# A change to a kernel

A Trainium2 kernel in raw Bass. Each change is traced through the code before it is run; then its result is given, and at the end why.

## The inputs

From the reference program:

~~~python
kernel_name = 'mk_seq_preln_d1_jaxref_r8_549cf1'
_drawn_inputs = setup_inputs
def setup_inputs(seed: int=0):
    np.random.seed(seed)
    _w = jnp.asarray
    def _L0_attn_setup():
        import jax, jax.numpy as jnp
        import numpy as np
        EPS = 1e-05
        HEADS = 16
        DIM_HEAD = 64
        SCALE = DIM_HEAD ** (-0.5)
        def _layernorm(x, g, b):
            mu = jnp.mean(x, axis=-1, keepdims=True)
            var = jnp.var(x, axis=-1, keepdims=True)
            return (x - mu) * jax.lax.rsqrt(var + EPS) * g + b
        key = jax.random.key(seed)
        ks = jax.random.split(key, 4)
        b, n, dim = (2, 256, 128)
        inner = HEADS * DIM_HEAD
        x = jax.random.normal(ks[0], (b, n, dim), dtype=jnp.float32)
        Wq = jax.random.normal(ks[1], (dim, inner), dtype=jnp.float32) * dim ** (-0.5)
        Wkv = jax.random.normal(ks[2], (dim, 2 * DIM_HEAD), dtype=jnp.float32) * dim ** (-0.5)
        Wo = jax.random.normal(ks[3], (inner, dim), dtype=jnp.float32) * inner ** (-0.5)
        return {'x': x, 'ln1_g': jnp.ones((dim,), jnp.float32), 'ln1_b': jnp.zeros((dim,), jnp.float32), 'Wq': Wq, 'Wkv': Wkv, 'Wo': Wo, 'ln2_g': jnp.ones((dim,), jnp.float32), 'ln2_b': jnp.zeros((dim,), jnp.float32)}
    _L0_attn_in = _L0_attn_setup()
    def _L0_ffn_setup():
        import jax, jax.numpy as jnp
        import numpy as np
        H = 128
        F = 512
        E = 8
        TOP_K = 2
        B, S = (1, 256)
        key = jax.random.key(seed)
        k0, k1, k2, k3 = jax.random.split(key, 4)
        hidden_states = jax.random.normal(k0, (B, S, H), dtype=jnp.float32)
        gate_w = jax.random.normal(k1, (E, H), dtype=jnp.float32) * 0.02
        gate_up_w = jax.random.normal(k2, (E, 2 * F, H), dtype=jnp.float32) * 0.02
        down_w = jax.random.normal(k3, (E, H, F), dtype=jnp.float32) * 0.02
        return {'hidden_states': hidden_states, 'gate_w': gate_w, 'gate_up_w': gate_up_w, 'down_w': down_w}
    _L0_ffn_in = _L0_ffn_setup()
    _d = {'L0_attn_x': _L0_attn_in['x'], 'L0_attn_ln1_g': _L0_attn_in['ln1_g'], 'L0_attn_ln1_b': _L0_attn_in['ln1_b'], 'L0_attn_Wq': _L0_attn_in['Wq'], 'L0_attn_Wkv': _L0_attn_in['Wkv'], 'L0_attn_Wo': _L0_attn_in['Wo'], 'L0_attn_ln2_g': _L0_attn_in['ln2_g'], 'L0_attn_ln2_b': _L0_attn_in['ln2_b'], 'L0_ffn_gate_w': _L0_ffn_in['gate_w'], 'L0_ffn_gate_up_w': _L0_ffn_in['gate_up_w'], 'L0_ffn_down_w': _L0_ffn_in['down_w']}
    _x0 = _d['L0_attn_x']
    _d['L0_attn_x'] = jax.random.normal(jax.random.fold_in(jax.random.key(seed), 1), (4, 512, 128), dtype=_x0.dtype)
    del _x0
    return _d
def setup_inputs(seed=0):
    import zlib
    import numpy as np
    out = dict(_drawn_inputs(seed))
    spreads = {'L0_attn_ln1_g': (1.0, 0.2),
     'L0_attn_ln1_b': (0.0, 0.1),
     'L0_attn_ln2_g': (1.0, 0.2),
     'L0_attn_ln2_b': (0.0, 0.1)}
    factors = {'L0_ffn_gate_w': 8.0, 'L0_ffn_gate_up_w': 8.0, 'L0_ffn_down_w': 8.0}
    for name, (base, spread) in spreads.items():
        noise = np.random.default_rng([zlib.crc32(name.encode()), seed]).standard_normal(out[name].shape)
        drawn = base * np.exp(spread * noise) if base else spread * noise
        out[name] = jnp.asarray(drawn.astype(out[name].dtype))
    for name, factor in factors.items():
        out[name] = (out[name] * factor).astype(out[name].dtype)
    return out
~~~

## The kernel

This version passes the check below. Parts that the changes do not touch are left out, as marked.

~~~python
from contextlib import ExitStack
import concourse.bass as bass
from concourse import mybir
F32 = mybir.dt.float32
F32R = mybir.dt.float32r
U32 = mybir.dt.uint32
ALU = mybir.AluOpType
ACT = mybir.ActivationFunctionType
AX_X = mybir.AxisListType.X
P = 128
HEADS = 16
DH = 64
EPS = 1e-5
UH = 8
UP = UH // 2
JT = 4
TOP_K = 2
Q_SLOTS = 10
SUM_SLOTS = 6
RAW_SLOTS = 5
SPREAD = 32
LOW_ROW = 32
def attention_schedule(units):
    slots, lead = UH * JT, MAX_LEAD
    placed = []
    def place(slot, order, kind, u, a):
        placed.append((slot, order, (kind, u, a)))
    for n, kind in enumerate(IN_STEPS):
        place(FIRST_V_AT if kind in ("V", "VC") else -1000 + n, 4, kind, 0, 0)
        for b in range(1, units // 2):
            place(2 * slots * (b - 1) + IN_AT[n] + (LATER if b == 1 else 0), 4, kind, b, 0)
    for b in range(units // 2 - 1):
        at, lag = (AFTER_AT, 2) if b < units // 2 - 2 else (LATE_AFTER_AT, 0.25)
        for n, kind in enumerate(AFTER_STEPS):
            place(2 * slots * (b + 1) + at[n], 4, kind, b, 0)
        for n in range(TOP_K * JT if b < units // 2 - 2 else EARLY_SENDS):
            place(2 * slots * (b + 1) + at[AFTER_STEPS.index("PLACE")] + lag * n, 4.5, "SEND", b, n)
    for pair in range(units * UP):
        u, p = divmod(pair, UP)
        at = (-30, -11, *FIRST_Q_AT)[pair] if pair < 4 else 8 * pair - 19 - lead
        place(at, 3, "Q", u, p)
        place(at + 1, 3, "QHI", u, p)
        place(-8 if pair == 1 else at + 1, 4, "QLO", u, p)
        for jt in range(JT):
            place(8 * pair + PV_AT[jt], 2, "PV", u, p * JT + jt)
        place(8 * pair + PV_AT[-1] + 1, 1, "RAW", u, p)
    for n in range(units * slots):
        u, a = divmod(n, slots)
        place(n, 0, "EXP", u, a)
        place(n - 15 if n < 12 else (n - 12) // 2 if n < 32 else n - 16 - lead, 1, "MAX", u, a)
    for n, (head, _) in enumerate(shifts(units)):
        place(FIRST_SHIFT_AT[n] if n < 2 else JT * head - lead + 1, 3, "SHIFT", n, 0)
    for u in range(units):
        after = slots * (u + 1)
        if u < units - 1:
            place(after + SUM_AT[0], 5, "SUM", u, 0)
            place(after + SUM_AT[1], 5, "SUM", u, 1)
            for n, kind in enumerate(RECIP_STEPS):
# ... lines 59 to 65 stand in the diff
            for n, (kind, a) in enumerate(LAST_STEPS):
                place(after + LAST_SUM_AT[1] + 1, 9 + n, kind, u, a)
    return [step for _, _, step in sorted(placed, key=lambda entry: entry[:2])]
MAX_LEAD = 6
IN_STEPS = ("STAT0", "APPLY0", "XT", "XL", "K", "KL", "V", "VC")
IN_AT = (5, 13, 17, 17, 21, 22, 25, 26)
# ... lines 72 to 79 stand in the diff
LAST_SUM_AT = (-7, 4)
LAST_STEPS = (("SUMS", 0), ("SPREAD", 0), ("RECIP", 0), ("GATHER", 0), ("NORM", 0), ("NORM", 1), ("OUT", 0),
              ("NORM", 2), ("OUT", 1), ("NORM", 3), ("OUT", 2), ("OUT", 3))
FIRST_Q_AT = (-3, 3)
FIRST_SHIFT_AT = (-7.5, 2)
FIRST_V_AT = 5
# ... lines 86 to 93 left out
ROW = P + 2
# ... lines 95 to 103 left out
def kernel_body(nc, x, ln1_g, ln1_b, wq, wkv, wo, ln2_g, ln2_b, gate_wT, gate_upT, downT,
                              eye, head_rows, sum_rows, low_parts, lower, out):
    NB, S, D = x.shape
    T = NB * S
    TPB = S // P
    E = gate_wT.shape[1]
    F = gate_upT.shape[2] // 2
    FC = F // P
    UNITS = NB * HEADS // UH
    PAIRS = HEADS // 2
    SCALE = float(DH) ** -0.5
    assert D == P and S == 4 * P and JT == TPB and UNITS == 2 * NB
    x_t = x.rearrange("b (p t) d -> b p t d", t=TPB)
    out_t = out.rearrange("b (p t) d -> b p t d", t=TPB)
    sorted_rows = nc.dram_tensor("sorted_rows", [(E + 1) * T, ROW], F32).ap()
# ... lines 119 to 122 left out
    for count, batches in ((LIST_TILES[0], NB - 2), (FIRST_TILES, NB - 1)):
        assert count * SLOT < TOP_K * batches * S - E * (SLOT - 1) + SLOT
    LB = NB - 1
    OLD_TILES = TOP_K * LB * S // SLOT + E - 1
    FILLS = (E + 1) * T // S
# ... lines 128 to 131 left out
    with ExitStack() as whole:
        def sb(stack, name, shape, dt=F32):
            return stack.enter_context(nc.sbuf_tensor(name, shape, dt))
        def ps(stack, name, shape):
            return stack.enter_context(nc.psum_tensor(name, shape, F32))
        def sem(name):
            return whole.enter_context(nc.semaphore(name))
# ... lines 139 to 147 left out
        yT = sb(whole, "yT", [P, S])
# ... lines 149 to 151 left out
        xr = sb(whole, "xr", [P, TOP_K, TPB, ROW])
        ids = sb(whole, "ids", [P, NB, TOP_K, TPB], U32)
        before = sb(whole, "before", [P, P])
# ... lines 155 to 184 left out
        tile_at = sb(whole, "tile_at", [P, 2, NT], U32)
        steps_more = sb(whole, "steps_more", [P, E, JS])
        steps_old = sb(whole, "steps_old", [P, E, JS])
        lengths = sb(whole, "lengths", [P, 2 * E])
        ends = sb(whole, "ends", [P, 2 * E])
# ... lines 190 to 196 stand in the diff
        headsel = sb(whole, "headsel", [P, UP, P], F32R)
        sums = sb(whole, "sums", [P, S])
        spread = sb(whole, "spread", [P, SPREAD])
        rinv = sb(whole, "rinv", [P, SPREAD])
        halves = sb(whole, "halves", [P, 2, SPREAD], F32R)
        rhl = sb(whole, "rhl", [P, S], F32R)
        raw = sb(whole, "raw", [P, RAW_SLOTS, S])
        ao = sb(whole, "ao", [P, 2, S])
        wof = sb(whole, "wof", [P, PAIRS, P])
        q_ps = ps(whole, "q_ps", [P, S])
        pv_ps = ps(whole, "pv_ps", [P, S])
        sum_ps = ps(whole, "sum_ps", [P, S])
        y_ps = ps(whole, "y_ps", [P, S])
        assert (NB - 1) % 2 == 1 and E == EXPERTS and S % SLOT == 0
# ... lines 211 to 241 left out
        w_in = [sem(f"w_in{e}") for e in range(E)]
# ... lines 243 to 253 left out
        def link_pool(pool, ins):
            ins.then_inc(pool_own, 1)
            count["pool"] += 1
            pool.wait_ge(pool_own, count["pool"])
# ... lines 258 to 270 left out
        def ln_rsqrt(pool, twice=False):
# ... lines 272 to 276 left out
            nc.gpsimd.tensor_scalar(neg_mean[:, :], moments[:, :, 0], -1.0, 1.0, ALU.mult, ALU.mult)
            link_pool(pool, nc.gpsimd.tensor_scalar(var_eps[:, :], moments[:, :, 1], scale, add, ALU.mult, ALU.add))
            link_pool(pool, nc.gpsimd.tensor_tensor(rstd[:, :], var_eps[:, :], minus_half[:, :], ALU.pow))
            nc.gpsimd.tensor_tensor(offset[:, :], neg_mean[:, :], rstd[:, :], ALU.mult).then_inc(ln_rstd, 1)
        def ln_apply(act, dst, src, tiles=range(TPB)):
            count["ln"] += 1
            act.wait_ge(ln_rstd, count["ln"])
            for t in tiles:
                last = nc.scalar.activation(dst[:, t, :], src[:, t, :], ACT.Identity, bias=offset[:, t:t + 1],
# ... lines 286 to 350 left out
        def after_gpsimd(pool, kind, b):
# ... lines 352 to 358 left out
            if kind == "YADD" and b < LB:
# ... lines 360 to 362 left out
                link_pool(pool, nc.gpsimd.tensor_tensor(z[:, :, :], z[:, :, :],
                                                        g2[:, :].unsqueeze(1).broadcast_to([P, TPB, P]), ALU.mult))
# ... lines 365 to 379 left out
        def last_norms(dve, kind, tiles, bank):
# ... lines 381 to 410 left out
            if kind == "XNORM":
# ... lines 412 to 415 left out
                for t in range(TPB):
                    last = nc.vector.tensor_scalar(xr[:, 0, t, 0:P], tiles[:, t, :], neg_mean[:, t:t + 1],
                                                   rstd[:, t:t + 1], ALU.add, ALU.mult)
                last.then_inc(x3_ready, 1)
        def after_vector(dve, kind, b, bank):
# ... lines 421 to 429 left out
            if kind == "CHOOSE0":
# ... lines 431 to 433 left out
                nc.vector.tensor_tensor(pr[:, :, :], logits, most[:, :].unsqueeze(2).broadcast_to([P, TPB, E]),
                                        ALU.subtract).then_inc(logit_less, 1)
            if kind == "CHOOSE1":
# ... lines 437 to 439 left out
                link(dve, nc.vector.tensor_tensor(pr[:, :, :], pr[:, :, :],
                                                  over[:, :].unsqueeze(2).broadcast_to([P, TPB, E]), ALU.mult))
            if kind == "CHOOSE2":
# ... lines 443 to 446 left out
                link(dve, nc.vector.tensor_tensor(eqs[:, :, :, :], eqs[:, :, :, :],
                                                  tri[:, :, :].unsqueeze(1).broadcast_to([P, TPB, E, E]), ALU.mult))
# ... lines 449 to 467 left out
            if kind == "CHOOSE5":
                link(dve, nc.vector.tensor_tensor(of_pick[:, :, :, :], pick[:, :, :, :],
                                                  pr[:, :, :].unsqueeze(1).broadcast_to([P, TOP_K, TPB, E]), ALU.mult))
# ... lines 471 to 473 left out
            if kind == "CHOOSE7":
                link(dve, nc.vector.reciprocal(over[:, :], most[:, :]))
                nc.vector.tensor_tensor(xr[:, :, :, P], share[:, :, :],
                                        over[:, :].unsqueeze(1).broadcast_to([P, TOP_K, TPB]), ALU.mult)
            if kind == "PLACE":
# ... lines 479 to 497 left out
                link(dve, nc.vector.tensor_tensor(of_pick[:, :, :, :], pick[:, :, :, :],
                                                  rank[:, :, :].unsqueeze(1).broadcast_to([P, TOP_K, TPB, E]),
                                                  ALU.mult))
# ... lines 501 to 506 left out
        def list_tiles(dve, kind, n):
# ... lines 508 to 510 left out
            if kind == "LIST0":
                link(dve, nc.vector.tensor_reduce(more[:, :], steps_more[:, :, :], AX_X, ALU.add))
                if n:
                    link(dve, nc.vector.tensor_tensor(more[:, :], more[:, :], begun[:, 0:E], ALU.subtract))
                other = more[:, :].unsqueeze(1).broadcast_to([P, E, E])
                link(dve, nc.vector.tensor_tensor(cmp[:, 0, :, :], other, tri[:, :, :], ALU.mult))
                link(dve, nc.vector.tensor_reduce(more_upto[:, :], cmp[:, 0, :, :], AX_X, ALU.add))
                link(dve, nc.vector.tensor_scalar(taken[:, :], more_upto[:, :], -1.0, float(count), ALU.mult, ALU.add))
# ... lines 519 to 521 left out
            if kind == "LIST1":
# ... lines 523 to 525 left out
                if n:
                    link(dve, nc.vector.tensor_tensor(turned_from[:, :], begun[:, 1:E + 1], begun[:, 0:E], ALU.subtract))
                    link(dve, nc.vector.tensor_tensor(more[:, :], more[:, :], turned_from[:, :], ALU.subtract))
            if kind == "LIST2":
                link(dve, nc.vector.tensor_tensor(passed[:, 0:count, 0:E], passed[:, 0:count, 0:E],
                                                  more[:, :].unsqueeze(1).broadcast_to(links), ALU.mult))
                link(dve, nc.vector.tensor_reduce(tile_j[:, 0:count], passed[:, 0:count, 0:E], AX_X, ALU.add))
                link(dve, nc.vector.tensor_tensor(tile_j[:, 0:count], places[:, 0:count], tile_j[:, 0:count], ALU.subtract))
# ... lines 534 to 537 left out
            if kind == "LIST3":
                set_list(dve, first, count)
                if n == len(LIST_TILES) - 1:
# ... lines 541 to 543 left out
                    link(dve, nc.vector.tensor_tensor(jumps[:, 0:E], starts[:, 1:E + 1], starts[:, 0:E], ALU.subtract))
                    link(dve, nc.vector.tensor_tensor(jumps[:, E:2 * E], starts[:, E + 1:2 * E + 1], starts[:, E:2 * E],
                                                      ALU.subtract))
                    link(dve, nc.vector.tensor_tensor(lengths[:, 0:E], starts[:, E:2 * E], starts[:, 0:E], ALU.subtract))
                    part_ends(dve, 0)
        def part_ends(dve, n):
            part = slice(n * E, (n + 1) * E)
            other = lengths[:, part].unsqueeze(1).broadcast_to([P, E, E])
            link(dve, nc.vector.tensor_tensor(cmp[:, n, :, :], other, tri[:, :, :], ALU.mult))
            link(dve, nc.vector.tensor_reduce(ends[:, part], cmp[:, n, :, :], AX_X, ALU.add))
            link(dve, nc.vector.tensor_tensor(ends[:, part], ends[:, part], lengths[:, part], ALU.add))
        def set_list(dve, first, count):
            link(dve, nc.vector.tensor_scalar(tile_j[:, 0:count], tile_j[:, 0:count], float(JS - 1), float(SLOT), ALU.min,
                                              ALU.mult))
            link(dve, nc.vector.scalar_tensor_tensor(out=tile_j[:, 0:count], in0=tile_e[:, 0:count], scalar=float(T),
                                                     in1=tile_j[:, 0:count], op0=ALU.mult, op1=ALU.add))
# ... lines 560 to 563 left out
        def list_rest(dve, kind):
            links = [P, REST, 2 * E]
            if kind == "LIST0":
                link(dve, nc.vector.tensor_reduce(more[:, :], steps_more[:, :, :], AX_X, ALU.add))
                link(dve, nc.vector.tensor_tensor(lengths[:, E:2 * E], more[:, :], starts[:, E:2 * E], ALU.subtract))
# ... lines 569 to 571 left out
            if kind == "LIST1":
# ... lines 573 to 575 left out
                link(dve, nc.vector.tensor_tensor(jumps[:, :], lengths[:, :], jumps[:, :], ALU.subtract))
                link(dve, nc.vector.tensor_scalar(second[:, :], tile_e[:, :], float(E) - 0.5, float(-E), ALU.is_gt, ALU.mult))
                link(dve, nc.vector.tensor_tensor(tile_e[:, :], tile_e[:, :], second[:, :], ALU.add))
            if kind == "LIST2":
                link(dve, nc.vector.tensor_tensor(passed[:, :, :], passed[:, :, :],
                                                  jumps[:, :].unsqueeze(1).broadcast_to(links), ALU.mult))
                link(dve, nc.vector.tensor_reduce(tile_j[:, :], passed[:, :, :], AX_X, ALU.add))
                link(dve, nc.vector.tensor_tensor(tile_j[:, :], places[:, :], tile_j[:, :], ALU.subtract))
                link(dve, nc.vector.tensor_tensor(tile_j[:, :], tile_j[:, :], starts[:, 0:1].broadcast_to([P, REST]),
                                                  ALU.add))
            if kind == "LIST3":
                set_list(dve, FIRST_TILES, REST)
# ... lines 588 to 595 stand in the diff
        names = """wkv_in wq_in wo_in ones_set wkv_split wq_split headsel_set
# ... lines 597 to 608 stand in the diff
        vector_heads = [h for h in range(UNITS * UH) if vector_sums(h)]
        vec_sum = sem("vec_sum")
        def sums_done(eng, heads):
            eng.wait_ge(head_sum, sum(h < heads for h in gpsimd_heads))
            if any(h < heads for h in vector_heads):
                eng.wait_ge(vec_sum, sum(h < heads for h in vector_heads))
        def tail_vector(dve, kind, u, a):
            if kind == "RECIP":
                dve.wait_ge(spread_in, 32 * (u + 1))
                link(dve, nc.vector.reciprocal(rinv[:, :], spread[:, :]))
                if u >= 1:
                    dve.wait_ge(rhl_in, 32 * u)
                link(dve, nc.vector.tensor_copy(halves[:, 0, :], rinv[:, :]))
                nc.vector.tensor_tensor(halves[:, 1, :], rinv[:, :], halves[:, 0, :].bitcast(F32),
                                        ALU.subtract).then_inc(recip_done, 1)
            if kind == "NORM":
                k = u * UP + a
# ... lines 626 to 632 stand in the diff
            if kind == "SPREAD":
                sp.wait_ge(sums_copied, u + 1)
                if u >= 1:
                    sp.wait_ge(recip_done, u)
                for half in range(2):
                    sp.dma_start(spread[half * P // 2:(half + 1) * P // 2, :],
                                 sums[half:P:32, :]).then_inc(spread_in, 16)
            if kind == "GATHER":
                sp.wait_ge(recip_done, u + 1)
                if u >= 1:
                    sp.wait_ge(norm_mm, u * UP)
                else:
                    sp.wait_ge(consts_set, 1)
                for part in range(2):
                    sp.dma_start(rhl[part * LOW_ROW:part * LOW_ROW + UH, :].bitcast(F32),
                                 halves[:, part, :].bitcast(F32)).then_inc(rhl_in, 16)
        def tail_scalar(act, kind, u, a):
            if kind == "SUMS":
                act.wait_ge(sum_mm, 2 * (u + 1))
                if u >= 1:
                    act.wait_ge(spread_in, 32 * u)
                nc.scalar.activation(sums[:, :], sum_ps[:, :], ACT.Copy).then_inc(sums_copied, 1)
            if kind == "RAW":
                k = u * UP + a
                act.wait_ge(pv_mm, k + 1)
                if k >= RAW_SLOTS:
                    act.wait_ge(ao_ready, k - RAW_SLOTS + 1)
                nc.scalar.activation(raw[:, k % RAW_SLOTS, :], pv_ps[:, :], ACT.Copy).then_inc(raw_ready, 1)
            if kind == "OUT" and (u * UP + a) % PAIRS == PAIRS - 1:
                b = (u * UP + a) // PAIRS
                act.wait_ge(out_mm, PAIRS * (b + 1))
                if b >= 1:
                    act.wait_ge(y_turned, b)
# ... lines 666 to 672 stand in the diff
                sums_done(pe, 4 * (k + 1))
                if a == 0 and u >= 1:
                    pe.wait_ge(ao_ready, u * UP)
                for i in range(4):
                    last = nc.tensor.matmul(sum_ps[32 * i:32 * i + 32, :],
                                            sumsel[:, a, :],
                                            psums[:, (4 * k + i) % SUM_SLOTS, :],
                                            start=(a == 0), stop=(a == 1), skip_group_check=True)
                last.then_inc(sum_mm, 1)
            if kind == "NORM":
                k = u * UP + a
                pe.wait_ge(rhl_in, 32 * (u + 1))
                if k >= 1:
                    pe.wait_ge(ao_ready, k)
                nc.tensor.matmul(sum_ps[:, :], headsel[:, a, :], rhl[:, :], start=True,
                                 stop=True).then_inc(norm_mm, 1)
# ... lines 689 to 706 stand in the diff
            xl = sb(att, "xl", [P, 2, S], F32R)
            wqh = sb(att, "wqh", [P, HEADS * DH], F32R)
            wql = sb(att, "wql", [P, HEADS * DH], F32R)
            gcol = sb(att, "gcol", [P, 1])
            bcol = sb(att, "bcol", [P, 1])
            xn = x3
            xnT = z[:, :, :].rearrange("p t d -> p (t d)")
            khh = sb(att, "khh", [P, 2, S], F32R)
            kly = sb(att, "kly", [P, 2, S], F32R)
            v = sb(att, "v", [P, 2, TPB, DH])
            wkh = sb(att, "wkh", [P, P], F32R)
            wkl = sb(att, "wkl", [P, P], F32R)
            wvh = sb(att, "wvh", [P, DH], F32R)
            wvl = sb(att, "wvl", [P, DH], F32R)
            less_max = sb(att, "less_max", [P, 2, 32], F32R)
# ... lines 722 to 728 stand in the diff
            wv_raw = prob[:, 1, 0, P:P + DH]
            hs_raw = raw[:, RAW_SLOTS - 1, :].rearrange("p (u n) -> p u n", n=P)
            max_ps = ps(att, "max_ps", [P, 2, S])
            s_ps = ps(att, "s_ps", [P, 2, S])
            blank_set = sem("blank_set")
# ... lines 734 to 738 left out
            block = att.enter_context(nc.Block())
            @block.sync
            def _(sp):
                sp.dma_start(x1[:, 0:TPB, :], x_t[0]).then_inc(x1_in[0], 16)
                for dst, src in ((ident[:, :], eye), (gcol[:, :], ln1_g.rearrange("(p o) -> p o", o=1)),
                                 (bcol[:, :], ln1_b.rearrange("(p o) -> p o", o=1)),
                                 (sumsel[:, :, :], sum_rows)):
                    sp.dma_start(dst, src).then_inc(consts_in, 16)
# ... lines 747 to 750 left out
                sp.dma_start(wof[:, :, :], wo.rearrange("(c p) n -> p c n", p=P)).then_inc(wo_in, 16)
                for half in range(2):
                    for part in range(2):
                        row = part * LOW_ROW + half * UH // 2
                        sp.dma_start(hs_raw[row:row + UH // 2, :, :],
                                     head_rows[half + 2 * part:P:32, :, :]).then_inc(hs_in, 16)
                for b in range(1, NB):
                    sp.dma_start(x1[:, b * TPB:(b + 1) * TPB, :], x_t[b]).then_inc(x1_in[b], 16)
                for dst, src in ((g2[:, :], ln2_g.partition_broadcast(P)), (b2[:, :], ln2_b.partition_broadcast(P)),
                                 (gw[:, :], gate_wT), (tri[:, :, :], lower)):
                    sp.dma_start(dst, src).then_inc(consts2_in, 16)
                for kind, u, a in steps:
                    tail_sync(sp, kind, u)
                    if kind == "SHIFT":
# ... lines 765 to 768 left out
                        for h in range(0, heads, 2):
                            slot = (head + h) % Q_SLOTS
                            first = (head % 4 + h) * JT
                            sp.dma_start(q_hm[DH:DH + 1, slot:slot + 2, :].bitcast(F32),
                                         mrow[first:first + 2 * JT, u % 2, :].bitcast(F32)).then_inc(mrow_in[u % 2], 16)
                        if u == 0:
                            sp.wait_ge(blank_set, 1)
                        for n in range(4 * u, min(4 * u + 4, FILLS)):
                            sp.dma_start(sorted_rows[n * S:(n + 1) * S, :].rearrange("(p r) c -> p r c", r=TPB),
# ... lines 778 to 785 stand in the diff
                    load_rows(sp, k, xs_early[:, k, :])
            @block.gpsimd
            def _(pool):
                nc.gpsimd.memset(idle_rows.bitcast(F32), 0.0).then_inc(idle_set, 1)
                nc.gpsimd.memset(minus_half[:, :], -0.5).then_inc(half_set, 1)
                pool.wait_ge(half_set, 1)
                def split(raw_ap, high, low, done):
                    link_pool(pool, nc.gpsimd.tensor_scalar(high, raw_ap, 1.0, 1.0, ALU.mult, ALU.mult))
                    nc.gpsimd.tensor_tensor(low, raw_ap, high.bitcast(F32), ALU.subtract).then_inc(done, 1)
                def set_constants(pool):
                    link_pool(pool, nc.gpsimd.memset(blank[:, :, :], 0.0))
                    nc.gpsimd.memset(blank[:, :, P + 1].bitcast(U32), NOWHERE).then_inc(blank_set, 1)
                    link_pool(pool, nc.gpsimd.memset(ones[:, :], 1.0))
                    nc.gpsimd.affine_select(out=before[:, :], in_=ones[:, :], pattern=[[1, P]],
                                            compare_op=ALU.is_gt, fill=0.0, base=0, channel_multiplier=-1)
                    nc.gpsimd.iota(ids[:, :, :, :], pattern=[[S, NB], [T, TOP_K], [1, TPB]], base=0,
# ... lines 802 to 809 left out
                for kind, u, a in steps:
                    if kind == "STAT0":
                        ln_rsqrt(pool, twice=True)
                    if kind == "STAT0" and u == 0:
                        pool.wait_ge(wkv_in, 48)
                        split(wk_raw, wkh[:, :], wkl[:, :], wkv_split)
                        split(wv_raw, wvh[:, :], wvl[:, :], wkv_split)
                        pool.wait_ge(wq_in, 16)
                        for first, end in zip(WQ_PAIRS, WQ_PAIRS[1:]):
                            part = slice(first * P, end * P)
                            split(wq_raw[:, part], wqh[:, part], wql[:, part], wq_split)
                    if kind == "Q":
                        k = u * UP + a
                        pool.wait_ge(q_hi, 2 * (k + 1))
                        slots = slice(2 * k % Q_SLOTS, 2 * k % Q_SLOTS + 2)
                        nc.gpsimd.tensor_scalar(q_hm[0:DH, slots, :], q_hl[0:DH, slots, :].bitcast(F32),
                                                1.0, 1.0, ALU.mult, ALU.mult).then_inc(q_top, 1)
                        if k == 0:
                            link_pool(pool, nc.gpsimd.memset(headsel[:, :, :].bitcast(F32), 0.0))
                            link_pool(pool, nc.gpsimd.memset(rhl[:, :].bitcast(F32), 0.0))
                            pool.wait_ge(hs_in, 64)
                            for part in range(2):
                                held = slice(part * LOW_ROW, part * LOW_ROW + UH)
                                nc.gpsimd.tensor_scalar(headsel[held, :, :], hs_raw[held, :, :], 1.0, 1.0, ALU.mult,
                                                        ALU.mult).then_inc(headsel_set, 1)
                                pool.wait_ge(headsel_set, part + 1)
                            set_constants(pool)
                    if kind == "EXP" and a % JT == JT - 1:
                        head = u * UH + a // JT
                        if not vector_sums(head):
# ... lines 840 to 842 left out
                                pool.wait_ge(head_sum, done)
                            nc.gpsimd.tensor_tensor(fold[:, :, :], prob[:, head % 4, 0:2, :],
                                                    prob[:, head % 4, 2:4, :], ALU.add).then_inc(prob_folded, 1)
                            pool.wait_ge(prob_folded, done + 1)
                            if head >= SUM_SLOTS:
# ... lines 848 to 853 stand in the diff
                                                ALU.subtract).then_inc(xl_ready, 1)
                    if (kind, u) == ("YT", 0) or (kind == "VC" and u >= 1):
                        add_offset(pool, u)
                    if kind in AFTER_STEPS:
                        after_gpsimd(pool, kind, u)
# ... lines 859 to 861 left out
            def _(dve):
                nc.vector.memset(kly[DH:DH + 1, :, :].bitcast(F32), 1.0).then_inc(ones_set, 1)
                link(dve, nc.vector.memset(less_max[:, :, :].bitcast(F32), 0.0))
                for kind, u, a in steps:
# ... lines 866 to 869 left out
                    if (kind, u) == ("APPLY0", 0):
                        dve.wait_ge(ln_rstd, 1)
                        for t in range(TPB // 2, TPB):
                            last = nc.vector.tensor_scalar(xn[:, t, :], x1[:, t, :], neg_mean[:, t:t + 1],
                                                           rstd[:, t:t + 1], ALU.add, ALU.mult)
                        last.then_inc(xn_ready, 1)
                    if kind == "XT":
# ... lines 877 to 882 left out
                        nc.vector.tensor_scalar(xnT[:, :], q_ps[:, :], gcol[:, :], bcol[:, :], ALU.mult,
                                                ALU.add).then_inc(xnT_sb, 1)
                    if kind == "XL" and b == 0:
                        dve.wait_ge(xh_ready, 1)
                        nc.vector.tensor_tensor(xl[:, 0, :], xnT[:, :], xh[:, 0, :].bitcast(F32),
                                                ALU.subtract).then_inc(xl_ready, 1)
                    if kind == "KL":
                        dve.wait_ge(kh_ready, b + 1)
                        nc.vector.tensor_tensor(kly[0:DH, b % 2, :], k_bank(b)[0:DH, :],
                                                khh[0:DH, b % 2, :].bitcast(F32),
                                                ALU.subtract).then_inc(kl_ready, 1)
                    if kind == "QLO":
                        for hd in range(2):
                            h = 2 * (u * UP + a) + hd
                            dve.wait_ge(q_hi, h + 1)
                            nc.vector.tensor_tensor(q_hl[DH:P, h % Q_SLOTS, :], q_ps[DH * hd:DH * hd + DH, :],
                                                    q_hl[0:DH, h % Q_SLOTS, :].bitcast(F32),
                                                    ALU.subtract).then_inc(q_lo, 1)
# ... lines 901 to 912 left out
                    if kind == "SHIFT":
# ... lines 914 to 918 left out
                        for n in range(P // 32):
                            part = slice(32 * n, 32 * n + 32)
                            last = nc.vector.transpose(mrow[:, u % 2, part].bitcast(F32),
                                                       less_max[part, group % 2, :].bitcast(F32))
# ... lines 923 to 939 left out
            def _(act):
                for kind, u, a in steps:
# ... lines 942 to 947 left out
                    if kind == "XT":
                        act.wait_ge(xnT_sb, b + 1)
                        if b >= 2:
                            act.wait_ge(q_mm, (b - 1) * PAIRS)
# ... lines 952 to 959 left out
                    if kind == "QHI":
                        k = u * UP + a
# ... lines 962 to 987 left out
            def _(pe):
                def product(dst, wh, wl, mh, ml, start, stop):
                    nc.tensor.matmul(dst, wh, mh, start=start, stop=False, skip_group_check=True)
                    nc.tensor.matmul(dst, wl, mh, start=False, stop=False, skip_group_check=True)
                    return nc.tensor.matmul(dst, wh, ml, start=False, stop=stop, skip_group_check=True)
                def bank_read(kind, u, a):
                    if kind in AFTER_STEPS:
                        return after_bank_read(kind, u)
                    return {"XT": (xnT_sb, u + 1), "K": (kl_ready, u + 1), "V": (v_ready, u + 1),
                            "Q": (q_lo, 2 * (u * UP + a + 1))}[kind]
                def keep_busy(times):
                    for _ in range(times):
                        nc.tensor.matmul(y_ps[:, :], idle_rows[:, 0:P], idle_rows, start=True, stop=True)
# ... lines 1001 to 1004 left out
                for kind, u, a in steps:
# ... lines 1006 to 1029 left out
                    if kind == "Q":
                        c = (u * UP + a) % PAIRS
                        if u * UP + a in WQ_PAIRS[:-1]:
# ... lines 1033 to 1049 left out
                    if kind == "EXP":
# ... lines 1051 to 1059 left out
                        if a % (2 * JT) == 0:
                            pe.wait_ge(q_top, u * UP + i // 2 + 1)
# ... lines 1062 to 1064 left out
                        slot = k // JT % Q_SLOTS
                        nc.tensor.matmul(s_ps[:, k % 2, :], khh[:, b % 2, keys], q_hl[:, slot, :],
                                         start=True, stop=False)
                        nc.tensor.matmul(s_ps[:, k % 2, :], kly[0:DH + 1, b % 2, keys],
                                         q_hm[0:DH + 1, slot, :],
                                         start=False, stop=True).then_inc(score_mm, 1)
                    if kind == "PV":
                        pair, jt = divmod(a, JT)
                        k = u * UP + pair
# ... lines 1074 to 1081 left out
                                                    prob[:, head % 4, jt, :], start=(jt == 0),
                                                    stop=(jt == JT - 1))
                        if jt == JT - 1:
                            last.then_inc(pv_mm, 1)
                    if (kind, u, a) == ("SUM", last_unit, 1):
# ... lines 1087 to 1097 stand in the diff
            EOW = 16
            xs_first = sb(moe, "xs_first", [P, FIRST_TILES - EARLY_ROWS, ROW])
            xeh = sb(moe, "xeh", [P, 2, P], F32R)
            xel = sb(moe, "xel", [P, 2, P], F32R)
            xe = sb(moe, "xe", [P, 2, P])
            gl = sb(moe, "gl", [P, 2, F])
            ha = sb(moe, "ha", [P, 2, F])
            ht = sb(moe, "ht", [P, 2, F])
            spare = sb(moe, "spare", [P, 1])
            xs_rest = psums[:, :, :].rearrange("p k c -> p (k c)")[:, 0:REST * ROW].rearrange("p (k c) -> p k c", c=ROW)
            eow = raw[:, :, :].rearrange("p k c -> p (k c)")[:, 0:EOW * P].rearrange("p (k c) -> p k c", c=P)
            part_in = raw_w[:, 0:NB * TOP_K * S].rearrange("p (b n t d) -> p b n t d", b=NB, n=TOP_K, t=TPB)
            gate_ps = ps(moe, "gate_ps", [P, 2, F])
            up_ps = ps(moe, "up_ps", [P, 2, F])
# ... lines 1112 to 1114 left out
            def down_ps(k):
                return (y_ps if k >= TWO_BANKS and k % 2 else sum_ps)[:, 0:P]
            bank = y_ps
# ... lines 1118 to 1121 left out
            names = """wh_ready wd_in xt_mm xeh_ready xel_ready gate_mm up_mm gelu_done ha_ready ht_mm ht_ready
                eow_ready out_ready out_sent wl_ready wl_pool""".split()
# ... lines 1124 to 1133 left out
            assert SEND_AT >= BETWEEN["PLACE"] and EOW >= TOP_K * TPB + 4
# ... lines 1135 to 1148 left out
            def low_gate_up(eng, e, done):
                eng.wait_ge(wh_ready, e + 1)
                cols = slice(e * GU, (e + 1) * GU)
                eng.tensor_tensor(wl[:, cols], raw_w[:, cols], wh[:, cols].bitcast(F32), ALU.subtract).then_inc(done, 1)
            def low_gate_up_pieces(pool, e):
                pool.wait_ge(wh_ready, e + 1)
                for n in range(2):
                    cols = slice(e * GU + n * F, e * GU + (n + 1) * F)
                    nc.gpsimd.tensor_tensor(wl[:, cols], raw_w[:, cols], wh[:, cols].bitcast(F32),
                                            ALU.subtract).then_inc(wl_pool, 1)
# ... lines 1159 to 1161 left out
            def load_part(eng, b, n):
                eng.dma_start(part_in[:, b, n, :, :], parts[n * T + b * S:n * T + (b + 1) * S, :].rearrange(
                    "(p t) d -> p t d", t=TPB)).then_inc(parts_in[b], 16)
            half_in = sem("half_in")
            def load_last(eng, n):
                for half in range(2):
                    t = slice(half * TPB // 2, (half + 1) * TPB // 2)
                    eng.dma_start(part_in[:, LB, n, t, :], parts[n * T + LB * S:n * T + NB * S, :].rearrange(
# ... lines 1170 to 1174 left out
            block2 = moe.enter_context(nc.Block())
            @block2.sync
            def _(sp):
                def load_down(e):
                    sp.dma_start(wd[:, e * DN:(e + 1) * DN].rearrange("p (c n) -> p c n", n=P),
# ... lines 1180 to 1230 left out
            def _(dve):
                def x_low(k):
# ... lines 1233 to 1235 left out
                    nc.vector.tensor_tensor(xel[:, k % 2, :], xt_ps[:, :], xeh[:, k % 2, :].bitcast(F32),
                                            ALU.subtract).then_inc(xel_ready, 1)
                def hidden(k):
# ... lines 1239 to 1242 left out
                    nc.vector.tensor_tensor(ha[:, k % 2, :], up_ps[:, k % 2, :], gl[:, k % 2, :],
                                            ALU.mult).then_inc(ha_ready, 1)
                def weigh(k):
# ... lines 1246 to 1248 left out
                    nc.vector.tensor_scalar(eow[:, k % EOW, :], down_ps(k), rows(k)[:, P:P + 1], None,
                                            ALU.mult).then_inc(eow_ready, 1)
# ... lines 1251 to 1279 left out
            def _(act):
                def high_weights(e):
                    gate_up = slice(e * GU, (e + 1) * GU)
                    act.wait_ge(w_in[e], 16)
                    nc.scalar.activation(wh[:, gate_up], raw_w[:, gate_up], ACT.Copy).then_inc(wh_ready, 1)
# ... lines 1285 to 1334 left out
            def _(pe):
                def turn_in(k):
                    if k == 0:
                        pe.wait_ge(raw_ready, UNITS * UP)
# ... lines 1339 to 1353 left out
                def turn_hidden(k):
# ... lines 1355 to 1357 left out
                    for c in range(FC):
                        part = slice(c * P, (c + 1) * P)
                        last = nc.tensor.transpose(ht_ps[:, part], ha[:, k % 2, part], ident[:, :])
                    last.then_inc(ht_mm, 1)
                def down(k):
# ... lines 1363 to 1365 left out
                    else:
                        pe.wait_ge(ao_ready, UNITS * UP)
# ... lines 1368 to 1383 left out
                def up(k):
                    if k >= 2:
                        pe.wait_ge(ha_ready, k - 1)
                    times(up_ps[:, k % 2, :], k, F).then_inc(up_mm, 1)
# ... lines 1388 to 1394 left out
                for e in range(E):
                    pe.wait_ge(w_in[e], 16)
# ... lines 1397 to 1405 left out
                tail_tensor(pe, "OUT", last_unit, 0)
                tail_tensor(pe, "NORM", last_unit, 2)
                turn_hidden(0)
                tail_tensor(pe, "OUT", last_unit, 1)
                tail_tensor(pe, "NORM", last_unit, 3)
                up(2)
                tail_tensor(pe, "OUT", last_unit, 2)
                tail_tensor(pe, "OUT", last_unit, 3)
# ... lines 1414 to 1443 left out
        for part in range(2):
# ... lines 1445 to 1464 left out
    data = {
        "x": plain("L0_attn_x"), "ln1_g": plain("L0_attn_ln1_g"), "ln1_b": plain("L0_attn_ln1_b"),
        "wq": plain("L0_attn_Wq"), "wkv": plain("L0_attn_Wkv"), "wo": plain("L0_attn_Wo"),
        "ln2_g": plain("L0_attn_ln2_g"), "ln2_b": plain("L0_attn_ln2_b"),
        "gate_wT": turned("L0_ffn_gate_w", 1, 0), "gate_upT": turned("L0_ffn_gate_up_w", 0, 2, 1),
        "downT": turned("L0_ffn_down_w", 0, 2, 1), **constants(),
# ... lines 1471 to 1480 left out
~~~

## The check

Each version is built for the chip and then run in the instruction-level simulator with its race detector on. The run must end, and the outputs must be finite and agree with the reference within bounds. A version can fail by a data race, a semaphore race, a deadlock, NaN or inf, wrong values, a read of memory that it has not written, or a refusal by the build. The simulator fills memory that was never written with NaN and refuses most reads of bytes that still belong to an earlier tile.

## Change 1, to the kernel above

~~~diff
--- before.py
+++ after.py
@@ -59,7 +59,9 @@
                 place(after + RECIP_AT[n], 5, kind, u, 0)
             for c in range(UP):
                 place(after + NORM_AT[c], 5, "NORM", u, c)
-                place(after + NORM_AT[c] + OUT_LAG, 5, "OUT", u, c)
+                if u < SPLIT_UNITS:
+                    place(after + LOW_AT[c], 5, "LOW", u, c)
+                place(after + OUT_AT[c], 5, "OUT", u, c)
         else:
             for c, at in enumerate(LAST_SUM_AT):
                 place(after + at, 6, "SUM", u, c)
@@ -72,8 +74,12 @@
 AFTER_AT = (29, 30, 33, 45, 51, 52, 54, 54, 55, 57, 58, 60, 61, 63, 65, 67, 69, 84, 88, 92, 95)
 LATE_AFTER_AT = (29, 30, 33, 40, 45, 47, 48, 48, 49, 50, 52, 53, 54, 54.5, 55, 55, 56, 58, 59, 60, 61)
 PV_AT = (6, 8, 9, 11)
-NORM_AT = (14, 17, 19, 22)
-OUT_LAG = 5
+NORM_AT = (14, 16, 19, 21)
+LOW_AT = (18, 18, 22, 22)
+OUT_AT = (21, 23, 25, 27)
+HL_SLOTS = 3
+FIRST_WEIGHTS = 4
+SPLIT_UNITS = 6
 RECIP_STEPS = ("SUMS", "SPREAD", "RECIP", "GATHER")
 RECIP_AT = (6, 6, 9, 9)
 SUM_AT = (-7, 5)
@@ -190,7 +196,6 @@
         starts = sb(whole, "starts", [P, 2 * E + 1])
         jumps = sb(whole, "jumps", [P, 2 * E])
         second = sb(whole, "second", [P, REST])
-        raw_w = sb(whole, "raw_w", [P, E * 2 * F])
         xs_early = sb(whole, "xs_early", [P, EARLY_ROWS, ROW])
         psums = sb(whole, "psums", [P, SUM_SLOTS, S])
         sumsel = sb(whole, "sumsel", [P, 3, 32])
@@ -588,8 +593,8 @@
         tile_expert = []
         def load_expert(pe, k):
             tile_expert.append(pe.value_load(tile_at[0:1, 0, k:k + 1], min_val=0, max_val=E - 1))
-        def load_gate_up(sp, e):
-            sp.dma_start(raw_w[:, e * 2 * F:(e + 1) * 2 * F], gate_upT[e]).then_inc(w_in[e], 16)
+        def load_gate_up(sp, e, dst):
+            sp.dma_start(dst, gate_upT[e]).then_inc(w_in[e], 16)
         def load_rows(sp, k, dst):
             at = sp.value_load(tile_at[0:1, 1, k:k + 1], min_val=0, max_val=(E + 1) * T - SLOT)
             sp.dma_start(dst, sorted_rows[bass.ds(at, SLOT), :]).then_inc(xs_in[tile_in(k)], 16)
@@ -597,12 +602,12 @@
             x_turned xnT_sb xh_ready xl_ready k_mm kh_ready kl_ready v_mm v_ready
             q_mm q_hi q_lo q_top max_mm max_done mrow_ready score_mm exp_done
             pv_mm raw_ready prob_folded head_sum sum_mm recip_done norm_mm ao_ready
-            out_mm sums_copied spread_in rhl_in hs_in""".split()
+            out_mm sums_copied spread_in rhl_in hs_in ah_ready al_ready wo_split""".split()
         (wkv_in, wq_in, wo_in, ones_set, wkv_split, wq_split, headsel_set,
          x_turned, xnT_sb, xh_ready, xl_ready, k_mm, kh_ready, kl_ready, v_mm, v_ready,
          q_mm, q_hi, q_lo, q_top, max_mm, max_done, mrow_ready, score_mm, exp_done,
          pv_mm, raw_ready, prob_folded, head_sum, sum_mm, recip_done, norm_mm, ao_ready,
-         out_mm, sums_copied, spread_in, rhl_in, hs_in) = [sem(n) for n in names]
+         out_mm, sums_copied, spread_in, rhl_in, hs_in, ah_ready, al_ready, wo_split) = [sem(n) for n in names]
         def vector_sums(head):
             return head // UH == last_unit and head % UH in VECTOR_HEADS
         gpsimd_heads = [h for h in range(UNITS * UH) if not vector_sums(h)]
@@ -626,7 +631,15 @@
                 dve.wait_ge(norm_mm, k + 1)
                 dve.wait_ge(raw_ready, k + 1)
                 if k >= 2:
-                    dve.wait_ge(out_mm, k - 1)
+                    if k - 2 < SPLIT_UNITS * UP:
+                        dve.wait_ge(al_ready, k - 1)
+                    else:
+                        dve.wait_ge(out_mm, k - 1)
+                if u < SPLIT_UNITS:
+                    if k >= HL_SLOTS:
+                        dve.wait_ge(out_mm, k - HL_SLOTS + 1)
+                    nc.vector.tensor_tensor(hl[:, 0, k % HL_SLOTS, :], sum_ps[:, :], raw[:, k % RAW_SLOTS, :],
+                                            ALU.mult).then_inc(ah_ready, 1)
                 nc.vector.tensor_tensor(ao[:, k % 2, :], sum_ps[:, :], raw[:, k % RAW_SLOTS, :],
                                         ALU.mult).then_inc(ao_ready, 1)
         def tail_sync(sp, kind, u):
@@ -666,7 +679,7 @@
                 if b >= 1:
                     act.wait_ge(logit_mm, b)
                 nc.scalar.activation(yT[:, :], y_ps[:, :], ACT.Copy).then_inc(y_ready, 1)
-        def tail_tensor(pe, kind, u, a):
+        def tail_tensor(pe, kind, u, a, split=None):
             b = u // 2
             if kind == "SUM":
                 k = 2 * u + a
@@ -689,18 +702,37 @@
             if kind == "OUT":
                 k = u * UP + a
                 c = k % PAIRS
-                pe.wait_ge(ao_ready, k + 1)
+                woh, wol, hl = split or (None, None, None)
                 if k == 0:
                     pe.wait_ge(wo_in, 16)
                 if c == 0 and b >= 1:
                     pe.wait_ge(y_ready, b)
-                nc.tensor.matmul(y_ps[:, :], wof[:, c, :], ao[:, k % 2, :], start=c == 0,
-                                 stop=c == PAIRS - 1).then_inc(out_mm, 1)
+                slot = k % HL_SLOTS
+                if u >= SPLIT_UNITS:
+                    pe.wait_ge(ao_ready, k + 1)
+                    nc.tensor.matmul(y_ps[:, :], wof[:, c, :], ao[:, k % 2, :], start=c == 0,
+                                     stop=c == PAIRS - 1).then_inc(out_mm, 1)
+                else:
+                    pe.wait_ge(wo_split, min(k, PAIRS - 1) + 1)
+                    pe.wait_ge(ah_ready, k + 1)
+                    nc.tensor.matmul(y_ps[:, :], woh[:, c, :], hl[:, 0, slot, :], start=c == 0, stop=False)
+                    nc.tensor.matmul(y_ps[:, :], wol[:, c, :], hl[:, 0, slot, :], start=False, stop=False)
+                    pe.wait_ge(al_ready, k + 1)
+                    nc.tensor.matmul(y_ps[:, :], woh[:, c, :], hl[:, 1, slot, :], start=False,
+                                     stop=c == PAIRS - 1).then_inc(out_mm, 1)
         last_pv = max(n for n, step in enumerate(steps) if step[0] == "PV")
         tail_steps = [step for step in steps[last_pv:] if step[0] in ("RAW", *RECIP_STEPS, "NORM", "OUT")]
         assert all(step in tail_steps or step[0] in ("PV", "SUM") for step in steps[last_pv:])
         steps = [step for step in steps if step not in tail_steps]
         with ExitStack() as att:
+            GU = 2 * F
+            raw_first = sb(att, "raw_first", [P, FIRST_WEIGHTS * GU])
+            with ExitStack() as split_units:
+                woh = sb(split_units, "woh", [P, PAIRS, P], F32R)
+                hl = sb(split_units, "hl", [P, 2, HL_SLOTS, S], F32R)
+            raw_late = sb(att, "raw_late", [P, (E - FIRST_WEIGHTS) * GU])
+            wol = sb(att, "wol", [P, PAIRS, P], F32R)
+            assert PAIRS * P + 2 * HL_SLOTS * S == (E - FIRST_WEIGHTS) * GU
             q_hl = sb(att, "q_hl", [P, Q_SLOTS, S], F32R)
             q_hm = sb(att, "q_hm", [P, Q_SLOTS, S], F32R)
             xh = sb(att, "xh", [P, 2, S], F32R)
@@ -722,7 +754,7 @@
             mrow = sb(att, "mrow", [32, 2, P], F32R)
             prob = sb(att, "prob", [P, 4, JT, S])
             fold = sb(att, "fold", [P, 2, S])
-            blank = raw_w[:, 0:TPB * ROW].rearrange("p (t c) -> p t c", c=ROW)
+            blank = raw_first[:, 0:TPB * ROW].rearrange("p (t c) -> p t c", c=ROW)
             idle_rows = q_hm[:, Q_SLOTS - 1, :]
             wq_raw = prob[:, 0, 0:2, :].rearrange("p a s -> p (a s)")
             wk_raw = prob[:, 1, 0, 0:P]
@@ -778,8 +810,12 @@
                                          blank[:, :, :]).then_inc(rows_filled, 16)
                     if kind == "V" and u == NB - 1:
                         sp.wait_ge(rows_filled, 16 * FILLS)
-                        for e in range(E):
-                            load_gate_up(sp, e)
+                        for e in range(FIRST_WEIGHTS):
+                            load_gate_up(sp, e, raw_first[:, e * GU:(e + 1) * GU])
+                    if (kind, u, a) == ("OUT", SPLIT_UNITS - 1, UP - 1):
+                        sp.wait_ge(out_mm, SPLIT_UNITS * UP)
+                        for n in range(E - FIRST_WEIGHTS):
+                            load_gate_up(sp, FIRST_WEIGHTS + n, raw_late[:, n * GU:(n + 1) * GU])
                 sp.wait_ge(tiles_ready, 1)
                 sp.wait_ge(rows_sent, 16 * TOP_K * TPB * (LB - 1))
                 for k in range(EARLY_ROWS):
@@ -848,6 +884,23 @@
                                 pool.wait_ge(sum_mm, (head - SUM_SLOTS) // 4 + 1)
                             nc.gpsimd.tensor_tensor(psums[:, head % SUM_SLOTS, :], fold[:, 0, :], fold[:, 1, :],
                                                     ALU.add).then_inc(head_sum, 1)
+                        if 2 <= head < 2 + PAIRS:
+                            if head == 2:
+                                pool.wait_ge(wo_in, 16)
+                            part = head - 2
+                            link_pool(pool, nc.gpsimd.tensor_scalar(woh[:, part, :], wof[:, part, :], 1.0, 1.0, ALU.mult,
+                                                                    ALU.mult))
+                            nc.gpsimd.tensor_tensor(wol[:, part, :], wof[:, part, :], woh[:, part, :].bitcast(F32),
+                                                    ALU.subtract).then_inc(wo_split, 1)
+                    if kind == "LOW":
+                        k = u * UP + a
+                        slot = k % HL_SLOTS
+                        if k >= HL_SLOTS:
+                            pool.wait_ge(out_mm, k - HL_SLOTS + 1)
+                        pool.wait_ge(ao_ready, k + 1)
+                        pool.wait_ge(ah_ready, k + 1)
+                        nc.gpsimd.tensor_tensor(hl[:, 1, slot, :], ao[:, k % 2, :], hl[:, 0, slot, :].bitcast(F32),
+                                                ALU.subtract).then_inc(al_ready, 1)
                     if kind == "XL" and u >= 1:
                         pool.wait_ge(xh_ready, u + 1)
                         nc.gpsimd.tensor_tensor(xl[:, u % 2, :], xnT[:, :], xh[:, u % 2, :].bitcast(F32),
@@ -1087,11 +1140,12 @@
                         pe.wait_ge(tiles_ready, 1)
                         for k in range(OPEN):
                             load_expert(pe, k)
-                    tail_tensor(pe, kind, u, a)
+                    tail_tensor(pe, kind, u, a, (woh, wol, hl))
                     if kind in AFTER_STEPS:
                         after_tensor(pe, kind, u, q_ps)
         with ExitStack() as moe:
             GU, DN = 2 * F, FC * P
+            raw_w = sb(moe, "raw_w", [P, E * GU])
             wh = sb(moe, "wh", [P, E * GU], F32R)
             wl = sb(moe, "wl", [P, E * GU], F32R)
             wd = sb(moe, "wd", [P, E * DN])
~~~

### Trace

1. Hunks in order.
   - Schedule: adds `LOW` steps for `u < SPLIT_UNITS` and places OUT from `OUT_AT`.
   - Constants: NORM_AT (14,16,19,21), LOW_AT (18,18,22,22), OUT_AT (21,23,25,27), 3 hl slots, 4 first weights, 6 split units.
   - `raw_w` leaves `whole`; `load_gate_up` takes a destination.
   - Three new semaphores: ah_ready, al_ready, wo_split.
   - DVE NORM: new waits and a second product, into `hl[:, 0]`.
   - PE OUT: three F32R matmuls for k < 24, the old F32 one from k = 24.
   - `att`: raw_first, woh and hl in an inner stack that closes, then raw_late, wol. `blank` moves to raw_first.
   - SP: four weights at V of the last batch, four after OUT 23.
   - Pool: wof split at heads 2..9, and LOW.
   - `moe`: raw_w becomes its first buffer.

2. Layout. E = 8, F = 512, GU = 1024. raw_first is 4·1024·4 = 16384 B. woh is 8·128·4 = 4096 B and hl is 2·3·512·4 = 12288 B, together 16384 B. raw_late is 4·1024·4 = 16384 B, so the stack puts it exactly over woh and hl, as the assert states. wol starts at 32768 B and does not touch them. In `moe`, `raw_w` of 32768 B is allocated first, at the base where `att` began. Experts 0..3 fall on raw_first and 4..7 on raw_late, and `e * GU` matches both destinations. The bytes read under the name raw_w were written by those DMAs, with `w_in[e]` waited for by ACT and PE.

3. Are woh and hl dead before raw_late is written? SP does `sp.wait_ge(out_mm, SPLIT_UNITS * UP)`, i.e. 24. OUT 23 follows all 24 OUTs on PE, where matmuls complete in program order. Before its last matmul PE waited for al_ready 24 (every LOW read and write of hl) and ah_ready 24 (every DVE write), and for wo_split 8 (every Pool access of woh). NORM and LOW for u ≥ 6 do not touch hl. Every access is covered.

4. Space. `att` grows by wol's 4096 B relative to the old raw_w plus att. The printed `att` buffers now sum to about 144 KB. The `whole` total cannot be formed because many declarations are left out. `moe` with raw_w has the old footprint. The space question remains a residual risk, with no printed line against it.

5. ao slots (2). NORM k writes ao[k%2], and the reader of k-2 is LOW when k-2 < 24. The wait is al_ready ≥ k-1, which is LOW k-2 done. k = 2: al_ready 1. k = 25: al_ready 24, LOW 23 done. k = 26: out_mm 25, so OUT 24, which read ao directly, is done. PE does not read ao below k = 24. The counts are exact.

6. hl slots (3). NORM k waits for out_mm ≥ k-2, which is OUT k-3, the last reader of slot k%3. k = 3: out_mm 1. k = 23: out_mm 21. LOW's write of hl[:, 1] uses the same count. LOW reads hl[:, 0] after ah_ready k+1 and ao after ao_ready k+1. OUT reads hl[:, 0] after ah_ready k+1 and hl[:, 1] after al_ready k+1.

7. sum_ps and raw now have two DVE reads. The first product signals ah_ready only, while PE's next NORM and ACT's RAW wait for ao_ready, raised by the second. The Trainium skill's PSUM page calls the VectorE queue strict FIFO, and the DVE page says the next op does not start until the pipe empties, so the first read is over. The two products write different buffers, and neither reads the other's result. Each has one PSUM input, which is legal.

8. Could NORM 3 lock up? In units 0 to 5, DVE NORM a = 3 (slot 21) needs out_mm k-2, i.e. OUT a = 0, also slot 21. Both have order 5. The sort key is `entry[:2]`, and the sort is stable, so placement order decides: c = 0 places its OUT before c = 3 places NORM. PE therefore issues OUT 0 before NORM 3. OUT 0 needs LOW 0 (slot 18), which needs NORM 0 (slot 14). No cycle.

9. The other waits, in units 0 to 5. NORM 2 (19) needs LOW 0 (18) and the previous unit's OUT 3. NORM 0 needs the previous unit's LOW 2 and OUT 1. NORM 1 (16) needs the previous LOW 3 and OUT 2. LOW 1 (18) needs NORM 1 (16). LOW 2 (22) needs NORM 2 (19). LOW 3 (22) needs NORM 3 (21) and OUT 0 (21). In units 0 to 5, every one of these waits points backward in the shared order.

10. Neighbours of the moved NORM and OUT. GATHER is at 9, before NORM 0 at 14. The next SUM 0 is at after+25 and needs all four ao_ready; NORM 3 is at 21. RAW k = 5 at slot 52 needs ao_ready 1, and NORM 0 is at 46. OUT 3 at 27 remains before AFTER_AT[0] = 29. The `y_ready` wait at c = 0 is kept.

11. wof split. Head h ends in EXP slot 4h+3: head 2 at 11, head 9 at 39. The first OUT is at 32+21 = 53. Parts 0..7 give wo_split 1..8, and OUT k waits for `min(k, PAIRS - 1) + 1`. Pool waits for wo_in 16 at head 2. The high part is linked before the subtraction reads it. The EXP branch containing this code runs for each of these heads, outside `if not vector_sums(head)`.

12. Accumulation on y_ps. `start` is true only on the first matmul of c = 0 and `stop` only on the third of c = 7, with all three on the same columns. Units 6 and 7 make up batch 3, so the plain F32 form covers whole groups and no group mixes the forms. Numerically, woh·h + wol·h + woh·l drops only low·low. The rounding idiom is the one already used for Wq, and `ao` minus `hl` high is the remainder of the same product.

13. SP. blank occupies 520 words of raw_first and is read until `rows_filled`, 16·FILLS, which is waited for before the first load. The OUT 23 step sits at slot 192+27 = 219. Unit 5's SPREAD and GATHER (198, 201) are already issued, and unit 6's come later, so the new SP wait cannot block its own supplier. It is outside tail_steps, since the last PV is at 259. LOW steps end at slot 214, so the assert on steps after `last_pv` holds.

14. Calls in `moe` to tail_tensor pass no split, but they are for last_unit = 7, the F32 branch; `(None, None, None)` is never indexed. The other phase boundary change is that `wh` moves 4096 B relative to att's q_hl. Block 1 ends before block2 is opened. The exact synchronisation at a Block's end is not printed.

15. Use of woh and hl handles after their stack closes: slices are still taken from the Python objects. Whether the builder objects is not shown, and the Trainium skill does not say.

16. Weighing: every new wait count is exact and the order is acyclic. The riskiest access is the late DMA into raw_late over woh and hl, closed by `sp.wait_ge(out_mm, SPLIT_UNITS * UP)`. Residual doubt lies in the unformed space total and the closed-stack handles. The forecast is a pass.

Verdict before the run: it passes the check (chance of passing: 80 in 100).

### Result

The version read memory that it had not written, or went out of bounds.

~~~text
RuntimeError: Attempt to read data for sbuf tensor raw_w (id: 95) accessed memory that's potentially conflicting with
  - raw_first (line 140, 
~~~

## Trying a fix

The message, cut after "line 140,", says that a read of sbuf tensor raw_w (id 95) met bytes still held by raw_first; 140 belongs to raw_first's entry. In `att`, SP loads experts 0 to 3 into raw_first, 4 · 1024 · 4 = 16384 bytes. In `moe`, `raw_w = sb(moe, "raw_w", [P, E * GU])` names those bytes anew, and `high_weights` reads raw_w, under which nothing wrote them. Step 2 took equal addresses for enough. Moving raw_w out of `whole` set this off; raw_late has the same slip for experts 4 to 7. The weights need one tensor, live from the loads through `moe`. Allocating raw_w in `whole` after woh and hl have been placed over its upper half and released supplies it. Mending only the readers could miss uses in left-out lines.

~~~diff
--- before.py
+++ after.py
@@ -725,11 +725,11 @@
         assert all(step in tail_steps or step[0] in ("PV", "SUM") for step in steps[last_pv:])
         steps = [step for step in steps if step not in tail_steps]
+        GU = 2 * F
+        with ExitStack() as split_units:
+            sb(split_units, "raw_first", [P, FIRST_WEIGHTS * GU])
+            woh = sb(split_units, "woh", [P, PAIRS, P], F32R)
+            hl = sb(split_units, "hl", [P, 2, HL_SLOTS, S], F32R)
+        raw_w = sb(whole, "raw_w", [P, E * GU])
         with ExitStack() as att:
-            GU = 2 * F
-            raw_first = sb(att, "raw_first", [P, FIRST_WEIGHTS * GU])
-            with ExitStack() as split_units:
-                woh = sb(split_units, "woh", [P, PAIRS, P], F32R)
-                hl = sb(split_units, "hl", [P, 2, HL_SLOTS, S], F32R)
-            raw_late = sb(att, "raw_late", [P, (E - FIRST_WEIGHTS) * GU])
             wol = sb(att, "wol", [P, PAIRS, P], F32R)
             assert PAIRS * P + 2 * HL_SLOTS * S == (E - FIRST_WEIGHTS) * GU
@@ -755,5 +755,5 @@
             prob = sb(att, "prob", [P, 4, JT, S])
             fold = sb(att, "fold", [P, 2, S])
-            blank = raw_first[:, 0:TPB * ROW].rearrange("p (t c) -> p t c", c=ROW)
+            blank = raw_w[:, 0:TPB * ROW].rearrange("p (t c) -> p t c", c=ROW)
             idle_rows = q_hm[:, Q_SLOTS - 1, :]
             wq_raw = prob[:, 0, 0:2, :].rearrange("p a s -> p (a s)")
@@ -812,9 +812,9 @@
                         sp.wait_ge(rows_filled, 16 * FILLS)
                         for e in range(FIRST_WEIGHTS):
-                            load_gate_up(sp, e, raw_first[:, e * GU:(e + 1) * GU])
+                            load_gate_up(sp, e, raw_w[:, e * GU:(e + 1) * GU])
                     if (kind, u, a) == ("OUT", SPLIT_UNITS - 1, UP - 1):
                         sp.wait_ge(out_mm, SPLIT_UNITS * UP)
-                        for n in range(E - FIRST_WEIGHTS):
-                            load_gate_up(sp, FIRST_WEIGHTS + n, raw_late[:, n * GU:(n + 1) * GU])
+                        for e in range(FIRST_WEIGHTS, E):
+                            load_gate_up(sp, e, raw_w[:, e * GU:(e + 1) * GU])
                 sp.wait_ge(tiles_ready, 1)
                 sp.wait_ge(rows_sent, 16 * TOP_K * TPB * (LB - 1))
@@ -1146,5 +1146,4 @@
         with ExitStack() as moe:
             GU, DN = 2 * F, FC * P
-            raw_w = sb(moe, "raw_w", [P, E * GU])
             wh = sb(moe, "wh", [P, E * GU], F32R)
             wl = sb(moe, "wl", [P, E * GU], F32R)
~~~

Every weight byte is now written and read under raw_w, at the addresses the change chose. The placeholder raw_first puts woh and hl exactly over experts 4 to 7, and `wait_ge(out_mm, SPLIT_UNITS * UP)` still guards those loads. The space total is unchanged. The new risk is that raw_w's lower half is written while woh and hl are still read; that holds if the simulator tracks ownership by byte. Wrong values hidden behind the refusal are possible. Chance of passing: 77 in 100.

The patched version passed the check.

The run confirms that one tensor over those bytes passes, also with its lower half loaded while `woh` and `hl` are in use; it does not show what a chip does, where the patched version was not run. By the printed layout, addresses and waits are unchanged, so only the checker's objection goes. Nothing of the change is given up. "Nothing wrote them" overlooks `load_part`, through `part_in`; "every weight byte" overlooks `wd`.

## Why change 1 failed

The rule comes from the check's statement: most reads through a tensor of bytes that still belong to an earlier one are refused. Before the change, one `raw_w` in `whole` was the destination of `load_gate_up` and the source of every printed read of those weights, so writer and reader shared a tensor across both phases.

By the printed layout the DMAs put each expert at the same offset where `raw_w` is read, behind `w_in[e]`. A chip has no tensor names, so it would likely read the right weights (not run): only the checker objects.

The trace in hindsight. Step 2 went wrong. It found that "the bytes read under the name raw_w were written by those DMAs" and accepted matching offsets with `w_in[e]` as sufficient. The only printed writes through the new tensor in `moe` are `load_part` and `load_last`, by way of the view `part_in`, and they bring in parts, not weights.

Step 15 doubted the handles of a closed stack, but asked about `woh` and `hl`; the patched version uses those the same way, so that doubt was not the fault.

Step 7 also overstated its ground. The Trainium skill's page on the Vector engine limits the pipeline flush: a next op that is not held starts earlier. The flush does not by itself show that the first product has finished reading. The patch leaves those two products alone, and its run raised nothing.

To carry over. When a change splits a buffer or redeclares it in a later scope, check for each read that its bytes were last written through the same tensor, after that tensor was allocated and before the read. Equal addresses and correct semaphores alone do not satisfy this simulator.
